# A change to a kernel

A Trainium2 kernel in Tile for eight cores. Each change is traced through the code before it is run; then its result is given, and at the end why.

## The inputs

From the reference program:

~~~python
kernel_name = 'mk_sandwich_d1_jaxref_r4_2019e7'
~~~

The reference program's inputs, by name, type and shape, before any split over the cores:

~~~text
L0_attn_x: bfloat16 [4, 1024, 512]
L0_attn_w_qkv: bfloat16 [1536, 512]
L0_attn_b_qkv: bfloat16 [1536]
L0_attn_w_out: bfloat16 [512, 512]
L0_attn_b_out: bfloat16 [512]
L0_ffn_router_weight: bfloat16 [8, 512]
L0_ffn_gate_up_proj: bfloat16 [8, 704, 512]
L0_ffn_down_proj: bfloat16 [8, 512, 352]
L0_ffn_sh_gate_w: bfloat16 [1408, 512]
L0_ffn_sh_up_w: bfloat16 [1408, 512]
L0_ffn_sh_down_w: bfloat16 [512, 1408]
L0_ffn_shared_gate_w: bfloat16 [1, 512]
~~~

## The kernel

This version passes the check below. Parts that the changes do not touch are left out, as marked.

~~~python
import math
import ml_dtypes
import numpy as np
from concourse import bass, mybir
from concourse.libnrt import PhysicalAddress, get_dma_mask_from_physical, logical_to_physical_core_id
ALL = ("core_a", "core_b", "hbm")
BF = mybir.dt.bfloat16
HF = mybir.dt.float16
F32 = mybir.dt.float32
U32 = mybir.dt.uint32
I32 = mybir.dt.int32
ACT = mybir.ActivationFunctionType
ALU = mybir.AluOpType
AX = mybir.AxisListType
RG = [list(range(8))]
EPS = 1e-5
CAP = 160
NQ = 8 * CAP // 128
NO = 7
EARLY = 7
ROW = 516
FAR = 1 << 20
def input_shard_spec():
    return {
        "L0_attn_x": (("core_a", "core_b"), "hbm", None),
        "L0_ffn_gate_up_proj": (ALL, None, None),
        "L0_ffn_down_proj": (ALL, None, None),
        "L0_ffn_sh_gate_w": (ALL, None),
        "L0_ffn_sh_up_w": (ALL, None),
        "L0_ffn_sh_down_w": (ALL, None),
    }
def _consts():
    n_h = 16
    start = 2.0 ** (-(2.0 ** (-(math.log2(n_h) - 3))))
    slope = np.array([start ** (i + 1) for i in range(n_h)], dtype=np.float64)
    lam = np.exp(-slope)
    pos = np.arange(128, dtype=np.float64)
    diff = pos[None, :] - pos[:, None]
    mask = np.zeros((128, 4, 4, 128))
    qdec = np.zeros((128, 4, 128))
    lamn = np.zeros((128, 4, 4, 32))
    kdec = np.zeros((128, 16))
    for g in range(4):
        for j in range(4):
            h = 4 * g + j
            mask[:, j, g, :] = np.where(diff >= 0, lam[h] ** np.maximum(diff, 0), 0.0)
            qdec[32 * j : 32 * j + 32, g, :] = lam[h] ** (pos + 1.0)
            kdec[:, h] = lam[h] ** (127.0 - pos)
            for n in range(4):
                lamn[32 * j : 32 * j + 32, n, g, :] = lam[h] ** (128.0 * n)
    hf = np.float16
    ident_h = np.eye(128).astype(hf)
    upper = (pos[:, None] < pos[None, :]).astype(hf)
    ones_h = np.ones((128, 128), hf)
    hfc = np.concatenate(
        [ident_h, qdec.reshape(128, 512).astype(hf), upper, ones_h, mask.reshape(128, 2048).astype(hf)], axis=1
    )
    bfc = np.eye(128).astype(ml_dtypes.bfloat16)
    odd = np.zeros((128, 8))
    odd[:, 1::2] = 1.0
    iota8 = np.tile(np.arange(8.0), (128, 1))
    e = np.arange(8)
    tri = np.tile(((e[None, :] < e[:, None]) * 128.0).reshape(1, 64), (128, 1))
    thr = np.tile(CAP + np.arange(4) * 128.0, (128, 1))
    jv = np.tile(np.arange(8.0) * 128.0, (128, 1))
    first = np.tile(np.arange(8.0) * CAP, (128, 1))
    late = np.tile(128.0 * NQ - CAP - CAP * np.arange(8.0), (128, 1))
    fc = np.concatenate([lamn.reshape(128, 512), kdec, odd, iota8, tri, thr, jv, first, late], axis=1).astype(np.float32)
    pair = (np.arange(2)[None, :, None] * 512 + np.arange(4)[None, None, :] * 128 + np.arange(128)[:, None, None])
    pair = pair.reshape(128, 8).astype(np.uint32)
    init = np.zeros((128, ROW // 2), np.uint32)
    init[:, 256] = FAR
    return hfc, bfc, fc, pair, init
def kernel(tc, ins, outs):
    nc = tc.nc
    PE = mybir.EngineType.PE
    out = outs[0]
    x = ins["L0_attn_x"]
    hfc_np, bfc_np, fc_np, pair_np, init_np = _consts()
    hfc_d = nc.inline_tensor(hfc_np, name="hfc")
    bfc_d = nc.inline_tensor(bfc_np, name="bfc")
    fc_d = nc.inline_tensor(fc_np, name="fc")
    pair_d = nc.inline_tensor(pair_np, name="pairc")
    init_d = nc.inline_tensor(init_np, name="initc")
    hS = nc.dram_tensor("hS", [(NQ + NO) * 128, ROW], HF)
    yD = nc.dram_tensor("yD", [1024, 512], BF)
    with (
        tc.sbuf_pool(name="per", bufs=1) as per,
        tc.sbuf_pool(name="wk", bufs=2) as wk,
        tc.psum_pool(name="ps", bufs=4) as ps,
    ):
        att_cm = tc.sbuf_pool(name="att", bufs=1)
        att = att_cm.__enter__()
        pid = nc.vector.partition_id()
        def psum(shape, dt, name):
            return ps.tile(shape, dt, tag="ps", name=name)
        def psum2(shape, dt, name):
            return ps.tile(shape, dt, tag="sc", name=name)
        order = tc.manual_schedule()
        order.__enter__()
        xs = per.tile([128, 4, 512], BF, tag="xs", name="xs")
        xv = x[:, :, :].rearrange("a (t p) h -> p (a t) h", p=128)
        nc.sync.dma_start(out=xs[:, 0:1], in_=xv[:, 0:1])
        nc.scalar.dma_start(out=xs[:, 1:2], in_=xv[:, 1:2])
        nc.sync.dma_start(out=xs[:, 2:4], in_=xv[:, 2:4])
        hfc = per.tile([128, 2944], HF, name="hfc_s")
        nc.scalar.dma_start(out=hfc[:, 0:128], in_=hfc_d[:, 0:128])
        b12 = att.tile([12, 128], BF, name="b12")
        nc.scalar.dma_start(out=b12[:], in_=ins["L0_attn_b_qkv"][:].rearrange("(a b) -> a b", a=12))
        bfc = per.tile([128, 128], BF, name="bfc_s")
        nc.scalar.dma_start(out=bfc[:], in_=bfc_d[:, :])
        wqkv = per.tile([128, 4, 1536], BF, tag="wqkv", name="wqkv")
        for part in (1, 2, 0):
            sl = slice(part * 512, part * 512 + 512)
            nc.sync.dma_start_transpose(out=wqkv[:, :, sl], in_=ins["L0_attn_w_qkv"][sl, :])
        vbias = att.tile([128, 512], BF, name="vbias")
        nc.sync.dma_start(out=vbias[:], in_=ins["L0_attn_b_qkv"][1024:1536].unsqueeze(0).broadcast_to([128, 512]))
        fc = per.tile([128, 512 + 16 + 8 + 8 + 64 + 4 + 8 + 8 + 8], F32, name="fc_s")
        nc.sync.dma_start(out=fc[:], in_=fc_d[:, :])
        m_gu = att.tile([128, 4, 2, 176], BF, name="m_gu")
        nc.sync.dma_start_transpose(out=m_gu[:, :, 0, :], in_=ins["L0_ffn_sh_gate_w"][:, :])
        nc.sync.dma_start_transpose(out=m_gu[:, :, 1, :], in_=ins["L0_ffn_sh_up_w"][:, :])
        m_egu = att.tile([128, 4, 704], BF, name="m_egu")
        nc.sync.dma_start_transpose(out=m_egu[:], in_=ins["L0_ffn_gate_up_proj"][0, :, :])
        nc.sync.dma_start(out=hfc[:, 896:2944], in_=hfc_d[:, 896:2944])
        m_sd = per.tile([128, 11, 64], BF, name="m_sd")
        nc.sync.dma_start_transpose(out=m_sd[:], in_=ins["L0_ffn_sh_down_w"][:, :])
        wout = att.tile([128, 4, 512], BF, name="wout")
        nc.sync.dma_start_transpose(out=wout[:], in_=ins["L0_attn_w_out"][:, :])
        nc.sync.dma_start(out=hfc[:, 128:896], in_=hfc_d[:, 128:896])
        rwn = att.tile([9, 512], BF, name="rwn")
        nc.sync.dma_start(out=rwn[0:8, :], in_=ins["L0_ffn_router_weight"][:, :])
        nc.sync.dma_start(out=rwn[8:9, :], in_=ins["L0_ffn_shared_gate_w"][:, :])
        obias = att.tile([1, 512], BF, name="obias")
        nc.sync.dma_start(out=obias[:], in_=ins["L0_attn_b_out"][:].rearrange("(a b) -> a b", a=1))
        pairt = per.tile([128, 8], U32, name="pairt")
        nc.sync.dma_start(out=pairt[:], in_=pair_d[:, :])
        initt = att.tile([128, ROW // 2], U32, name="initt")
        nc.sync.dma_start(out=initt[:], in_=init_d[:, :])
        ednat = att.tile([128, 4, 352], BF, name="ednat")
        nc.sync.dma_start(
            out=ednat[:], in_=ins["L0_ffn_down_proj"][0, :, :].rearrange("(a p) i -> p a i", p=128)
        )
        nc.sync.dma_start(
            out=hS[:, :].rearrange("(j p) r -> p j r", p=128),
            in_=initt[:].bitcast(HF).unsqueeze(1).broadcast_to([128, NQ + NO, ROW]),
        )
        ident = hfc[:, 0:128]
        qdec = hfc[:, 128:640].rearrange("p (g c) -> p g c", g=4)
        upper = hfc[:, 640:768]
        ones_h = hfc[:, 768:896]
        mask = hfc[:, 896:2944].rearrange("p (a b) -> p a b", a=4)
        lamn = fc[:, 0:512]
        kdec = fc[:, 512:528]
        oddt = fc[:, 528:536]
        iota8 = fc[:, 536:544]
        tri = fc[:, 544:608].rearrange("p (a b) -> p a b", a=8)
        thr = fc[:, 608:612]
        jv = fc[:, 612:620]
        first = fc[:, 620:628]
        late = fc[:, 628:636]
        neghalf = per.tile([128, 4], F32, name="neghalf")
        nc.gpsimd.memset(neghalf[:], -0.5)
        ones = per.tile([1, 128], BF, name="ones")
        nc.gpsimd.memset(ones[:], 1.0)
        bd = att.tile([128, 4, 4, 128], HF, name="bd")
        nc.gpsimd.memset(bd[:], 0.0)
        sloc = att.tile([128, 5, 128], F32, name="sloc")
        nc.gpsimd.memset(sloc[:, 0, :], 0.0)
# ... lines 170 to 173 left out
        a_gu = per.tile([128, 8, 8, 176], BF, name="a_gu")
        a_egu = per.tile([128, 8, 4, 704], BF, name="a_egu")
        a_ed = per.tile([128, 8, 3, 512], BF, name="a_ed")
        a_st = per.tile([128, 8, 128], HF, name="a_st")
        m_st = per.tile([128, 128], HF, name="m_st")
        def rstd_of(var, rstd, k):
            ve = wk.tile([128, k], F32, tag=f"ve{k}", name="ve")
            nc.vector.tensor_scalar_add(ve[:], var, EPS)
            nc.gpsimd.tensor_tensor(out=rstd, in0=ve[:], in1=neghalf[:, 0:k], op=ALU.pow)
        def stats(src, mv):
            st = wk.tile([128, 6], F32, tag="st", name="st", bufs=4)
            nc.vector.bn_stats(out=st[:], in_=src)
            nc.vector.bn_aggr(out=mv, in_=st[:])
        u = per.tile([128, 4, 512], HF, name="u")
        sh2 = per.tile([128, 4], F32, name="sh2")
        hT = per.tile([128, 4, 512], HF, name="hT")
        rw_s = per.tile([128, 4, 16], BF, name="rw_s")
        gate = per.tile([128, 4], F32, name="gate")
        posu = per.tile([128, 2, 4], U32, name="posu")
        ej = per.tile([1, 16], I32, name="ej")
        if True:
            zk = att.tile([128, 2 * 4 * ROW], HF, tag="zk", name="zk")
            zT = zk[:, 0:2048].rearrange("p (a b) -> p a b", a=4)
            kd = zk[:, 2048:4096].rearrange("p (a b) -> p a b", a=4)
            mv1 = att.tile([128, 4, 2], F32, name="mv1")
            rs1 = att.tile([128, 4], F32, name="rs1")
            zs = []
            def znorm(t):
                z = wk.tile([128, 512], HF, tag="z", name="z", bufs=4)
                nc.vector.tensor_scalar(
                    out=z[:], in0=xs[:, t, :], scalar1=mv1[:, t, 0:1], scalar2=rs1[:, t : t + 1],
                    op0=ALU.subtract, op1=ALU.mult,
                )
                zs.append(z)
# ... lines 208 to 224 left out
            def bcast(k, dst, src, pattern, cc=cc, sems=sems):
                inc = cc.remote_dma_broadcast_einops(dst, src, remote_sem=sems[k], repeat=pattern)
                cc.wait_inc(sems[k], inc, acquire=[dst])
            bt = psum2([128, 12], BF, "bt")
            nc.tensor.transpose(bt[:], b12[:], bfc[0:12, 0:12])
            bcol = att.tile([128, 12], F32, name="bcol")
            nc.scalar.copy(bcol[:], bt[:])
            def ztrans(t):
                tp = psum([128, 4, 128], HF, "tp")
                for hc in range(4):
                    nc.tensor.transpose(tp[:, hc, :], zs[t][:, hc * 128 : hc * 128 + 128], ident)
                if t < 3:
                    nc.scalar.copy(zT[:, :, t * 128 : t * 128 + 128], tp[:])
                else:
                    nc.vector.tensor_copy(zT[:, :, t * 128 : t * 128 + 128], tp[:])
            qT = att.tile([128, 4, 512], HF, name="qT")
            qdT = att.tile([128, 4, 512], HF, name="qdT")
            kT = att.tile([128, 4, 512], HF, name="kT")
            vv = att.tile([128, 4, 512], HF, name="vv")
            def kproj(g, half):
                ts = slice(half * 256, half * 256 + 256)
                pk = psum2([128, 256], F32, "pk")
                for hc in range(4):
                    nc.tensor.matmul(
                        pk[:], wqkv[:, hc, 512 + g * 128 : 640 + g * 128], zT[:, hc, ts], start=hc == 0, stop=hc == 3
                    )
                nc.scalar.activation(kT[:, g, ts], pk[:], ACT.Identity, bias=bcol[:, 4 + g : 5 + g])
# ... lines 252 to 261 left out
            def vproj(t):
                pv = psum([128, 512], F32, "pv")
                for hc in range(4):
                    nc.tensor.matmul(
                        pv[:], zT[:, hc, t * 128 : t * 128 + 128], wqkv[:, hc, 1024:1536], start=hc == 0, stop=hc == 3
                    )
                nc.vector.tensor_tensor(out=vv[:, t, :], in0=pv[:], in1=vbias[:], op=ALU.add)
            def kdecay(n):
                tk = psum2([128, 16, 32], HF, "tk")
                for g in range(4):
                    nc.tensor.transpose(
                        tk[:, 4 * g : 4 * g + 4, :].rearrange("p a b -> p (a b)"), kT[:, g, n * 128 : n * 128 + 128], ident
                    )
                nc.vector.tensor_tensor(
                    out=kd[:, n, :].rearrange("p (h d) -> p h d", h=16),
                    in0=tk[:],
                    in1=kdec.unsqueeze(2).broadcast_to([128, 16, 32]),
                    op=ALU.mult,
                )
            def qproj(g, half):
                ts = slice(half * 256, half * 256 + 256)
                pq = psum([128, 256], F32, "pq")
                for hc in range(4):
                    nc.tensor.matmul(
                        pq[:], wqkv[:, hc, g * 128 : g * 128 + 128], zT[:, hc, ts], start=hc == 0, stop=hc == 3
                    )
                nc.scalar.activation(qT[:, g, ts], pq[:], ACT.Identity, bias=bcol[:, g : g + 1])
            def qdecay(half):
                ts = slice(half * 256, half * 256 + 256)
                for g in range(4):
                    nc.vector.tensor_tensor(
                        out=qdT[:, g, ts].rearrange("p (n c) -> p n c", n=2),
                        in0=qT[:, g, ts].rearrange("p (n c) -> p n c", n=2),
                        in1=qdec[:, g : g + 1, :].broadcast_to([128, 2, 128]),
                        op=ALU.mult,
                    )
            par = att.tile([128, 1], F32, name="par")
            nc.vector.tensor_copy(par[:], oddt[:, bass.ds(pid, 1)])
            lamp = att.tile([128, 512], HF, name="lamp")
            nc.vector.tensor_scalar_mul(lamp[:], lamn, par[:])
            tmps = {}
            def uproj(n):
                up = psum([128, 4, 32], F32, "up")
                for h in range(16):
                    hs = slice(h * 32, h * 32 + 32)
                    j = h % 4
                    nc.tensor.matmul(up[32 * j : 32 * j + 32, h // 4, :], kd[:, n, hs], vv[:, n, hs], start=True, stop=True)
                upv = up[:].rearrange("p g d -> p (g d)")
                if n:
                    nc.vector.tensor_add(sloc[:, n + 1, :] if n < 3 else m_st[:], tmps[n][:], upv)
                else:
                    nc.vector.tensor_copy(sloc[:, 1, :], upv)
            def decay(n):
                tmps[n] = wk.tile([128, 128], F32, tag="stmp", name="stmp")
                nc.vector.tensor_mul(tmps[n][:], sloc[:, n, :], lamn[:, 128:256])
# ... lines 317 to 329 left out
            mvo = att.tile([128, 4, 2], F32, name="mvo")
            r2 = att.tile([128, 4], F32, name="r2")
            r3 = att.tile([128, 4], F32, name="r3")
            raws = {}
            sTms, oaccs, aTs, pos_ = {}, {}, {}, {}
            def fill(bank, k):
                for _ in range(k):
                    nc.tensor.matmul(bank, wout[:, 0, 0:128], wout[:, 0, :], start=True, stop=True, skip_group_check=True)
            def mask_mul(n, j):
                eng = nc.gpsimd if n == 2 and j == 2 or n == 1 and j == 3 else nc.vector
                src = raws[n, j][:] if (n, j) in raws else scs[n][j][:].rearrange("p g c -> p (g c)")
                eng.tensor_tensor(out=sTms[n][:, j, :], in0=src, in1=mask[:, j, :], op=ALU.mult)
            def raw_copy(n, j):
                raw = raws[n, j] = att.tile([128, 512], HF, tag="raw", name="raw", bufs=8)
                nc.scalar.copy(raw[:], scs[n][j][:].rearrange("p g c -> p (g c)"))
            scs = {}
            def scores(n, direct=False, copies=True):
                cs = slice(n * 128, n * 128 + 128)
                if n < 2:
                    sTm = sTms[n] = att.tile([128, 4, 512], HF, name=f"sTm{n}")
                else:
                    if n == 2:
                        sTms["late"] = per.tile([128, 2, 4, 512], HF, tag="wqkv", name="sTm_late")
                    sTm = sTms[n] = sTms["late"][:, n - 2]
                sc = scs[n] = [psum2([128, 4, 128], F32, f"sc{j}") for j in range(4)]
                for j in range(4):
# ... lines 356 to 358 left out
                for j in range(4 if copies else 0):
                    src = sc[j][:].rearrange("p g c -> p (g c)")
                    if direct and j == 0:
                        nc.vector.tensor_tensor(out=sTm[:, j, :], in0=src, in1=mask[:, j, :], op=ALU.mult)
                    else:
                        raw_copy(n, j)
                        mask_mul(n, j)
            def intra_bank(n, k):
                oaccs[n] = psum([128, 4, 128], F32, "oacc")
                fill(oaccs[n][:].rearrange("p g c -> p (g c)"), k)
# ... lines 369 to 382 left out
            def states():
                carry = att.tile([128, 4, 128], HF, name="carry")
                nc.vector.tensor_tensor(
                    out=carry[:], in0=a_st[:, bass.ds(pid & 6, 1), :].broadcast_to([128, 4, 128]),
                    in1=lamp[:].rearrange("p (n f) -> p n f", n=4), op=ALU.mult,
                )
                tot = att.tile([128, 4, 128], HF, name="tot")
# ... lines 390 to 395 left out
            def inter(n):
                cs = slice(n * 128, n * 128 + 128)
                for g in range(4):
                    nc.tensor.matmul(
                        oaccs[n][:, g, :], bd[:, n, g, :], qdT[:, g, cs], start=False, stop=g == 3, skip_group_check=True
                    )
            def inter_copy(n):
                aT = aTs[n] = att.tile([128, 4, 128], HF, tag="aT", name="aT", bufs=2)
                nc.scalar.copy(aT[:], oaccs[n][:])
            sto = {}
            def po_bank(t, k):
                po = pos_[t] = psum([128, 512], F32, "po") if t < 2 else psum2([128, 512], F32, "po")
                fill(po[:], k)
            def proj(t, k=0):
                if t not in pos_:
                    po_bank(t, k)
                po = pos_[t]
                nc.tensor.matmul(po[:], ones[:], obias[:], start=True, stop=False)
                for g in range(4):
                    nc.tensor.matmul(po[:], aTs[t][:, g, :], wout[:, g, :], start=False, stop=g == 3)
            def rsqrt(dst, var):
                rstd_of(var, dst, 1)
            def bs_o(t):
                sto[t] = wk.tile([128, 6], F32, tag="st", name="st", bufs=4)
                nc.vector.bn_stats(out=sto[t][:], in_=pos_[t][:])
            def ag_o(t):
                nc.vector.bn_aggr(out=mvo[:, t, :], in_=sto[t][:])
                rsqrt(r2[:, t : t + 1], mvo[:, t, 1:2])
            su = att.tile([128, 4], F32, name="su")
            ssu = att.tile([128, 4], F32, name="ssu")
            mu = att.tile([128, 4], F32, name="mu")
            m2 = att.tile([128, 4], F32, name="m2")
            def mk_u(t):
                nc.vector.scalar_tensor_tensor(
                    out=u[:, t, :], in0=pos_[t][:], scalar=r2[:, t : t + 1], in1=xs[:, t, :],
                    op0=ALU.mult, op1=ALU.add, accum_out=su[:, t : t + 1],
                )
                sq = wk.tile([128, 512], HF, tag="z", name="sq", bufs=4)
                nc.scalar.activation(
                    sq[:], u[:, t, :], ACT.Square, scale=512.0 ** -0.5, accum_out=ssu[:, t : t + 1]
                )
            def mean_u(t):
                c = slice(t, t + 1)
                nc.vector.tensor_scalar_mul(mu[:, c], su[:, c], 1.0 / 512)
                nc.vector.tensor_scalar(
                    out=m2[:, c], in0=mu[:, c], scalar1=mu[:, c], scalar2=EPS, op0=ALU.mult, op1=ALU.subtract
                )
            def var_u(t):
                c = slice(t, t + 1)
                nc.vector.tensor_sub(m2[:, c], ssu[:, c], m2[:, c])
                nc.gpsimd.tensor_tensor(out=r3[:, c], in0=m2[:, c], in1=neghalf[:, c], op=ALU.pow)
            def norm(t):
                nc.vector.tensor_scalar(
                    out=hrow[:, 0, t, 0:512], in0=u[:, t, :], scalar1=mu[:, t : t + 1], scalar2=r3[:, t : t + 1],
                    op0=ALU.subtract, op1=ALU.mult,
                )
            def htrans(t, both=False):
                tp2 = psum([128, 4, 128], HF, "tp2")
                for hc in range(4):
                    nc.tensor.transpose(tp2[:, hc, :], hrow[:, 0, t, hc * 128 : hc * 128 + 128], ident)
                m = 2 if both else 4
                nc.scalar.copy(hT[:, 0:m, t * 128 : t * 128 + 128], tp2[:, 0:m])
                if both:
                    nc.vector.tensor_copy(hT[:, m:4, t * 128 : t * 128 + 128], tp2[:, m:4])
            def fill_ps(k):
                fill(psum([128, 512], F32, "idle")[:], k)
# ... lines 462 to 464 left out
            def gu_mm(half, b, mid=None, bank=psum2):
                if not acts:
                    acts.append(per.tile([128, 11, 512], BF, tag="wqkv", name="act"))
# ... lines 468 to 478 left out
            def gu_post(half, b):
                ts = slice(half * 256, half * 256 + 256)
                pg, pu = gus[half, b]
                sg = gu_silu(half, b)
                nc.vector.tensor_mul(acts[0][:, b, ts], pu[:], sg[:])
            def gu_silu(half, b):
                if (half, b) not in sgs:
                    if not half or b < EARLY:
                        sg = wk.tile([128, 256], BF, tag="sg", name="sg", bufs=2)
                    else:
                        sg = ffn.tile([128, 256], BF, tag="sg", name="sg", bufs=4)
                    sgs[half, b] = sg
                    nc.scalar.activation(sg[:], gus[half, b][0][:], ACT.Silu)
                return sgs[half, b]
            def gu_evac(half, b):
                pg, pu = gus[half, b]
                sg = gus[half, b] = att.tile([128, 2, 256], BF, tag="raw", name="sgu", bufs=8)
                nc.scalar.activation(sg[:, 0], pg[:], ACT.Silu)
                nc.scalar.copy(sg[:, 1], pu[:])
            def gu_mul(half, b):
                ts = slice(half * 256, half * 256 + 256)
                sg = gus[half, b]
                nc.vector.tensor_mul(acts[0][:, b, ts], sg[:, 0], sg[:, 1])
            def shared_gu(half, lo, hi):
                for b in range(lo, hi):
                    gu_mm(half, b)
                    gu_post(half, b)
            m_eds = []
            def own_down(b):
                if not b:
                    m_eds.append(per.tile([128, 3, 512], BF, tag="xs", name="m_ed"))
                m_ed = m_eds[0]
                lo = (0, 128, 224)[b]
                td = psum([128, 4, 128], BF, "td")
                for a in range(4):
                    nc.tensor.transpose(td[:, a, :], ednat[:, a, lo : lo + 128], bfc[:])
                nc.scalar.copy(m_ed[:, b, :], td[:].rearrange("p a b -> p (a b)"))
                if b == 2:
                    nc.vector.memset(m_ed[0:32, 2, :], 0.0)
            def router_w():
                rT = psum([128, 4, 16], BF, "rT")
                for hc in range(4):
                    nc.tensor.transpose(rT[:, hc, 0:9], rwn[:, hc * 128 : hc * 128 + 128], bfc[0:9, 0:9])
                nc.scalar.copy(rw_s[:, :, 0:9], rT[:, :, 0:9])
            hrow_t = att.tile([128, 2 * 4 * ROW], HF, tag="zk", name="hrow")
# ... lines 524 to 585 left out
            ag_o(2)
            htrans(1)
            proj(3, 1)
            mk_u(2)
            mean_u(2)
            bs_o(3)
            ag_o(3)
            var_u(2)
            gu_mm(0, 0)
            gu_evac(0, 0)
            mk_u(3)
            mean_u(3)
            norm(2)
            gu_mm(0, 1)
            gu_evac(0, 1)
            gu_mm(0, 2)
            htrans(2)
            var_u(3)
            gu_evac(0, 2)
            lg = psum([128, 4, 16], F32, "lg")
            ls = att.tile([128, 4, 16], F32, name="ls")
            mx = att.tile([128, 4, 8], F32, name="mx")
            mi = att.tile([128, 4, 8], U32, name="mi")
            def logits(lo, hi):
                for t in range(lo, hi):
                    for hc in range(4):
                        nc.tensor.matmul(
                            lg[:, t, 0:9], hT[:, hc, t * 128 : t * 128 + 128], rw_s[:, hc, 0:9],
                            start=hc == 0, stop=hc == 3,
                        )
            def picks(lo, hi):
                nc.vector.tensor_copy(ls[:, lo:hi, 0:8], lg[:, lo:hi, 0:8])
                for t in range(lo, hi):
                    nc.vector.max(out=mx[:, t, :], in_=ls[:, t, 0:8])
                for t in range(lo, hi):
                    nc.vector.max_index(out=mi[:, t, :], in_max=mx[:, t, :], in_values=ls[:, t, 0:8])
            oh = att.tile([128, 2, 4, 8], F32, name="oh")
            ms = att.tile([128, 4, 8], HF, name="ms")
            rkf = att.tile([128, 4, 8], F32, name="rkf")
            base2 = att.tile([128, 8], F32, name="base2")
            cmp_ = att.tile([128, 8, 4], F32, name="cmp_")
            ntl = att.tile([128, 8], F32, name="ntl")
            cs_ = att.tile([128, 8, 9], F32, name="cs_")
            nc.gpsimd.tensor_copy(cs_[:, :, 8:9], late.unsqueeze(2))
            base = att.tile([128, 8], F32, name="base")
            slot = att.tile([128, 4, 8], F32, name="slot")
            prod = att.tile([128, 2, 4, 8], F32, name="prod")
            def bc48(v):
                return v.unsqueeze(1).broadcast_to([128, 4, 8])
            norm(3)
            htrans(3)
            logits(0, 3)
            picks(0, 3)
            gu_mm(0, 3, lambda: logits(3, 4))
            for t in range(4):
                nc.gpsimd.tensor_copy(hrow[:, 1, t, 0:512], hrow[:, 0, t, 0:512])
            picks(3, 4)
            dm = att.tile([128, 4], F32, name="dm")
            th = att.tile([128, 4], F32, name="th")
            nc.vector.tensor_sub(dm[:], mx[:, :, 0], mx[:, :, 1])
            nc.scalar.activation(th[:], dm[:], ACT.Tanh, scale=0.5)
            gth = att.tile([128, 4], F32, name="gth")
            nc.scalar.activation(gth[:], lg[:, :, 8], ACT.Tanh, scale=0.5)
            nc.vector.tensor_tensor(
                out=oh[:],
                in0=iota8.unsqueeze(1).unsqueeze(1).broadcast_to([128, 2, 4, 8]),
                in1=mi[:, :, 0:2].rearrange("p t k -> p k t").unsqueeze(3).broadcast_to([128, 2, 4, 8]),
                op=ALU.is_equal,
            )
            nc.vector.tensor_add(ms[:], oh[:, 0], oh[:, 1])
            rk = psum([128, 8, 8], F32, "rk")
            rkv = rk[:].rearrange("p a b -> p (a b)")
            msv = ms[:].rearrange("p a b -> p (a b)")
            tt = psum([128, 8], F32, "tt")
            def ranks():
                for t in range(4):
                    nc.tensor.matmul(tt[:], ones_h, ms[:, t, :], start=t == 0, stop=t == 3)
                nc.tensor.matmul(rkv[:, 0:32], upper, msv, start=True, stop=False, skip_group_check=True)
                for q in range(1, 4):
                    nc.tensor.matmul(
                        rkv[:, 8 * q : 32], ones_h, msv[:, 0 : 32 - 8 * q], start=False, stop=q == 3, skip_group_check=True
                    )
            for k, half in enumerate((0.5, -0.5)):
                nc.vector.tensor_scalar(
                    out=hrow[:, k, :, 514:516], in0=th[:].unsqueeze(2).broadcast_to([128, 4, 2]), scalar1=half, scalar2=0.5,
                    op0=ALU.mult, op1=ALU.add,
                )
            gu_mm(0, 4, ranks)
            gu_evac(0, 3)
            for b in range(4, 6):
                gu_evac(0, b)
                if b < 5:
                    gu_mm(0, b + 1)
            nc.vector.tensor_tensor(
                out=cmp_[:], in0=tt[:].unsqueeze(2).broadcast_to([128, 8, 4]),
                in1=thr.unsqueeze(1).broadcast_to([128, 8, 4]), op=ALU.is_gt,
            )
            nc.vector.tensor_reduce(out=ntl[:], in_=cmp_[:], axis=AX.X, op=ALU.add)
            nc.vector.tensor_tensor(out=rkf[:], in0=rk[:, 0:4, :], in1=bc48(first), op=ALU.add)
            nc.vector.tensor_tensor(out=cs_[:, :, 0:8], in0=tri, in1=ntl[:].unsqueeze(1).broadcast_to([128, 8, 8]), op=ALU.mult)
            nc.vector.tensor_reduce(out=base2[:], in_=cs_[:], axis=AX.X, op=ALU.add)
            nc.vector.scalar_tensor_tensor(
                out=slot[:], in0=rk[:, 0:4, :], scalar=CAP - 0.5, in1=bc48(base2[:]), op0=ALU.is_gt, op1=ALU.mult
            )
            nc.vector.tensor_add(slot[:], slot[:], rkf[:])
            nc.vector.tensor_tensor(
                out=prod[:].rearrange("p k t e -> p k (t e)"),
                in0=oh[:].rearrange("p k t e -> p k (t e)"),
                in1=slot[:].rearrange("p t e -> p (t e)").unsqueeze(1).broadcast_to([128, 2, 32]),
                op=ALU.mult,
            )
            with nc.allow_low_precision(reason="one integer and seven zeros"):
                nc.vector.tensor_reduce(
                    out=posu[:].rearrange("p k t -> p (k t)"), in_=prod[:].rearrange("p k t e -> p (k t) e"),
                    axis=AX.X, op=ALU.add,
                )
            scat = []
            for t in range(4):
                for k in range(2):
                    i = nc.gpsimd.indirect_dma_start(
                        out=hS[:, :],
                        out_offset=bass.IndirectOffsetOnAxis(ap=posu[:, k, t : t + 1], axis=0),
                        in_=hrow[:, k, t, :],
                        in_offset=None,
                    )
                    for p in scat:
                        tc.declare_no_dep(i.ins, p.ins, reason="slots are unique")
                    scat.append(i)
            ende = att.tile([1, 8], F32, name="ende")
            ecmp = att.tile([1, 8, 8], F32, name="ecmp")
            ejf = att.tile([1, 16], F32, name="ejf")
            v = nc.vector
            small = [
                lambda: v.scalar_tensor_tensor(
                    out=sh2[:], in0=mvo[:, :, 0], scalar=-1.0, in1=r2[:], op0=ALU.mult, op1=ALU.mult
                ),
                lambda: v.tensor_scalar(out=gate[:], in0=gth[:], scalar1=0.5, scalar2=0.5, op0=ALU.mult, op1=ALU.add),
                lambda: v.tensor_sub(base[0:1], base2[0:1], late[0:1]),
                lambda: v.scalar_tensor_tensor(
                    out=ende[:], in0=ntl[0:1], scalar=128.0, in1=base[0:1], op0=ALU.mult, op1=ALU.add
                ),
                lambda: v.tensor_reduce(out=ejf[:, 8:9], in_=ntl[0:1], axis=AX.X, op=ALU.add),
                lambda: v.tensor_tensor(
                    out=ecmp[:], in0=ende[:].unsqueeze(1).broadcast_to([1, 8, 8]),
                    in1=jv[0:1].unsqueeze(2).broadcast_to([1, 8, 8]), op=ALU.is_le,
                ),
                lambda: v.tensor_reduce(out=ejf[:, 0:8], in_=ecmp[:], axis=AX.X, op=ALU.add),
                lambda: v.tensor_scalar_min(ejf[:, 0:8], ejf[:, 0:8], 7.0),
                lambda: v.tensor_copy(ej[:, 0:9], ejf[:, 0:9]),
            ]
            for b in range(6, 11):
                gu_mm(0, b)
                gu_evac(0, b)
                gu_mul(0, 2 * b - 12)
                gu_mul(0, 2 * b - 11)
                if 7 <= b < 10:
                    own_down(b - 7)
            for b in range(EARLY):
                gu_mm(1, b)
                if not b:
                    gu_mul(0, 10)
                gu_post(1, b)
                for f in small[2 * b : 2 * b + 2] if b < EARLY - 1 else small[2 * b :]:
                    f()
            order.__exit__(None, None, None)
        cc_cm.__exit__(None, None, None)
        att_cm.__exit__(None, None, None)
        ffn_cm = tc.sbuf_pool(name="ffn", bufs=1, reuse_waits="tile")
        ffn = ffn_cm.__enter__()
        a_sd = ffn.tile([128, 11, 8, 64], BF, name="a_sd")
        if True:
            act = acts[0]
            XT = ffn.tile([128, 4, NQ * 128], HF, name="XT")
            ids = ffn.tile([128, NQ, 4], HF, name="ids")
            wts = ffn.tile([128, NQ, 1], F32, name="wts")
            tick = ffn.tile([1, 4], HF, name="tick")
            parts = (0, 160, 640, 1280)
            slots = hS[0 : NQ * 128, 512:516].rearrange("(s q c) r -> q c s r", s=2, q=4)
            for q in range(3):
                lo, hi = parts[q : q + 2]
                nc.sync.dma_start_transpose(out=XT[:, :, lo:hi], in_=hS[lo:hi, 0:512])
            nc.sync.dma_start(
                out=ids[:, 0:8, :], in_=hS[0 : NQ * 128, 512:516].rearrange("(e c) r -> c e r", e=8)[0:128]
            )
            for q in range(4):
                nc.sync.dma_start(out=ids[32 * q : 32 * q + 32, 8:10, :], in_=slots[q, 128:160])
            _, (nlate,) = nc.values_load_multi_w_load_instructions(
                ej[0:1, 8:9], min_val=0, max_val=NO,
                skip_runtime_bounds_check_because="8 experts with at most 512 of 1024 pairs",
            )
            def segments(j):
                if j < 8:
                    return [(0, 128, j, 0)]
                return [(32 * q, 32, 4 * (j - 8) + q, 128) for q in range(4)]
            def expert_act(eg, eu):
                es = ffn.tile([128, 352], BF, tag="esl", name="es")
                nc.scalar.activation(es[:], eg[:], ACT.Silu)
                at = ffn.tile([128, 352], BF, tag="atl", name="at")
                nc.vector.tensor_mul(at[:], eu[:], es[:])
                return at
            aT2s = {}
            def gate_up(e):
                eg = psum2([128, 3, CAP], F32, "eg")
                eu = psum2([128, 3, CAP], F32, "eu")
                for dst, off in ((eg, 0), (eu, 352)):
                    for b, lo in enumerate((0, 128, 224)):
                        for hc in range(4):
                            nc.tensor.matmul(
                                dst[:, b, :], a_egu[:, e, hc, off + lo : off + lo + 128],
                                XT[:, hc, e * CAP : (e + 1) * CAP], start=hc == 0, stop=hc == 3,
                            )
                es = ffn.tile([128, 3, CAP], BF, tag="es", name="es", bufs=3)
                nc.scalar.activation(es[:], eg[:], ACT.Silu)
                aT2s[e] = ffn.tile([128, 3, CAP], BF, tag="aT2", name="aT2", bufs=8)
                nc.vector.tensor_mul(aT2s[e][:], eu[:], es[:])
            def at_transposed(at):
                ap_ = psum([128, 3, 128], BF, "ap_")
                for b, lo in enumerate((0, 128, 224)):
                    nc.tensor.transpose(ap_[:, b, :], at[:, lo : lo + 128], bfc[:])
                aT2 = ffn.tile([128, 3, 128], BF, tag="aT2l", name="aT2")
                nc.vector.tensor_copy(aT2[:], ap_[:])
                return aT2
            yscat = []
            Y = ffn.tile([128, 2, 4, 512], BF, name="Y")
            yv = yD[:, :].rearrange("(k t p) h -> p k t h", k=2, p=128)
            def store_y(py, id_col, wt, late="", bufs=6):
                ys = ffn.tile([128, 512], BF, tag="ys" + late, name="ys", bufs=bufs)
                nc.scalar.activation(ys[:], py[:], ACT.Identity, scale=wt)
                return nc.gpsimd.indirect_dma_start(
                    out=yD[:, :],
                    out_offset=bass.IndirectOffsetOnAxis(ap=id_col.bitcast(U32), axis=0),
                    in_=ys[:],
                    in_offset=None,
                    bounds_check=1023,
                    oob_is_err=False,
                )
            def down(j):
                py = psum([128, 512], F32, "py")
                for b in range(3):
                    for p0, m, e, c0 in segments(j):
                        nc.tensor.matmul(
                            py[p0 : p0 + m, :], aT2s[e][:, b, c0 : c0 + m], a_ed[:, e, b, :],
                            start=b == 0, stop=b == 2, skip_group_check=True,
                        )
                i = store_y(py, ids[:, j, 0:2], wts[:, j])
                for p in yscat:
                    tc.declare_no_dep(i.ins, p.ins, reason="pair rows are unique, and none of chunk 0 past the whole tiles")
                yscat.append(i)
            def late_tile(k):
                rows = slice((NQ + k) * 128, (NQ + k) * 128 + 128)
                _, (e,) = nc.values_load_multi_w_load_instructions(
                    ej[0:1, k : k + 1], engines=[PE], min_val=0, max_val=7,
                    skip_runtime_bounds_check_because="ej counts experts and is clamped to 7",
                )
                xr = ffn.tile([128, 512], HF, tag="xr", name="xr")
                nc.sync.dma_start(out=xr[:], in_=hS[rows, 0:512])
                idk = ffn.tile([128, 4], HF, tag="idk", name="idk")
                nc.sync.dma_start(out=idk[:], in_=hS[rows, 512:516])
                wk1 = ffn.tile([128, 1], F32, tag="wk1", name="wk1")
                nc.vector.tensor_copy(wk1[:], idk[:, 2:3])
                xp = psum([128, 4, 128], HF, "xp")
                for hc in range(4):
                    nc.tensor.transpose(xp[:, hc, :], xr[:, hc * 128 : hc * 128 + 128], ident)
                xt = ffn.tile([128, 4, 128], HF, tag="xt", name="xt")
                nc.vector.tensor_copy(xt[:], xp[:])
                eg = psum([128, 352], F32, "eg")
                eu = psum([128, 352], F32, "eu")
                for dst, lo in ((eg, 0), (eu, 352)):
                    for hc in range(4):
                        nc.tensor.matmul(
                            dst[:], xt[:, hc, :], a_egu[:, bass.ds(e, 1), hc, lo : lo + 352], start=hc == 0, stop=hc == 3
                        )
                aT2 = at_transposed(expert_act(eg, eu))
                py = psum([128, 512], F32, "py")
                for b in range(3):
                    nc.tensor.matmul(py[:], aT2[:, b, :], a_ed[:, bass.ds(e, 1), b, :], start=b == 0, stop=b == 2)
                store_y(py, idk[:, 0:2], wk1[:], "l", 1)
            pfs = {}
            def shared_down(t, lo=0, hi=11):
                if lo == 0:
                    pfs[t] = psum2([128, 512], F32, "pf")
                for b in range(lo, hi):
                    nc.tensor.matmul(
                        pfs[t][:], act[:, b, t * 128 : t * 128 + 128], a_sd[:, b].rearrange("p r k -> p (r k)"),
                        start=b == 0, stop=b == 10,
                    )
            def load_y():
                for t in range(1, 4):
                    nc.sync.dma_start(out=Y[:, :, t, :], in_=yv[:, :, t, :])
            def pair_sum(t):
                nc.vector.tensor_add(Y[:, 0, t], Y[:, 0, t], Y[:, 1, t])
            vs = {}
            def combine(t):
                vs[t] = ffn.tile([128, 512], F32, tag="v", name="v", bufs=2)
                nc.vector.scalar_tensor_tensor(
                    out=vs[t][:], in0=pfs[t][:], scalar=gate[:, t : t + 1], in1=Y[:, 0, t], op0=ALU.mult, op1=ALU.add
                )
            tail = tc.manual_schedule(engines={PE, mybir.EngineType.Activation, mybir.EngineType.DVE})
            tail.__enter__()
            if True:
                gate_up(0)
                for q in range(3):
                    nc.gpsimd.tensor_copy(tick[:, q : q + 1], XT[0:1, 0, parts[q] : parts[q] + 1])
                cc2 = tc.collective(replica_groups=RG, shared_outs=[a_ed[:], a_sd[:], tick[:]], sems=2)
                cc = cc2.__enter__()
                bcast(1, a_ed[:], m_eds[0][:], "R p a k -> S p R a k", cc, cc.sems)
                bcast(0, a_sd[:], m_sd[:], "R p a k -> S p a R k", cc, cc.sems)
                cc2.__exit__(None, None, None)
                for j in range(1, 8):
                    gate_up(j)
                    if 3 <= j < 7:
                        nc.scalar.activation(u[:, j - 3, :], u[:, j - 3, :], ACT.Identity, bias=sh2[:, j - 3 : j - 2])
                nc.vector.tensor_copy(wts[:], ids[:, :, 2:3])
                for j in range(NQ):
                    down(j)
                    if j == 7:
                        i = nc.sync.dma_start(out=Y[:, :, 0, :], in_=yv[:, :, 0, :])
                        yscat.append(i)
                load_y()
                shared_down(0)
                shared_down(1, 0, 2)
            with tc.If(nlate > 0):
                for k in range(NO):
                    if k == 0:
                        late_tile(0)
                    else:
                        with tc.If(nlate > k):
                            late_tile(k)
                load_y()
        a_out = a_egu[:].rearrange("p a b c -> p (a b c)")[:, 0:16384].rearrange("p (t r h) -> p t r h", t=4, r=8)
        with tc.collective(replica_groups=RG, shared_outs=[a_out], sems=9) as cc:
            sems = cc.sems
            ov = out[:, :, :].rearrange("b (s t p) h -> t p (b s) h", s=2, p=128)
            mv4 = ffn.tile([128, 4, 2], F32, name="mv4")
            r4 = ffn.tile([128, 4], F32, name="r4")
            sty = {}
            def bs_y(t):
                sty[t] = wk.tile([128, 6], F32, tag="st", name="st", bufs=4)
                nc.vector.bn_stats(out=sty[t][:], in_=vs[t][:])
            def ag_y(t):
                nc.vector.bn_aggr(out=mv4[:, t, :], in_=sty[t][:])
                rstd_of(mv4[:, t, 1:2], r4[:, t : t + 1], 1)
            nm4 = ffn.tile([128, 4], F32, name="nm4")
            fny = {}
            def norm_y(t):
                fns = fny[t] = [ffn.tile([128, 256], HF, tag=f"fn{part}", name="fn", bufs=2) for part in range(2)]
                nc.vector.scalar_tensor_tensor(
                    out=nm4[:, t : t + 1], in0=mv4[:, t, 0:1], scalar=-1.0, in1=r4[:, t : t + 1], op0=ALU.mult, op1=ALU.mult
                )
                for part in range(2):
                    cs = slice(part * 256, (part + 1) * 256)
                    nc.scalar.activation(
                        fns[part][:], vs[t][:, cs], ACT.Identity, bias=nm4[:, t : t + 1], scale=r4[:, t : t + 1]
                    )
            def emit(t, between=None):
                for part in range(2):
                    cs = slice(part * 256, part * 256 + 256)
                    if part and between:
                        between()
                    nc.vector.tensor_add(a_out[:, t, 0, cs], fny[t][part][:], u[:, t, cs])
                    for arm in tc.SwitchCoreId([mybir.EngineType.Pool, mybir.EngineType.SP]):
                        rank = arm.logical % 8
                        chip = [
                            logical_to_physical_core_id(arm.logical - rank + r, arm.node_id_4, trn_type="TRN2")
                            for r in range(8)
                        ]
                        if rank:
                            pa = PhysicalAddress.from_phys(chip[0], node_id=arm.node_id_4)
                            send = cc.remote_dma(
                                a_out[:, t, rank, cs], a_out[:, t, 0, cs], remote_sem=sems[2 * t + part], pid=pa.pnc,
                                routing_id=pa.rid, dma_engine_mask=get_dma_mask_from_physical(chip[rank], chip[0]),
                                local_sem=sems[8],
                            )
                            for p in [egu_sent.ins, *cc.barrier_signals]:
                                tc.declare_no_dep(send.ins, p, reason="the sum that is sent has waited for it")
                            if t == 3 and part == 1:
                                n = get_dma_mask_from_physical(chip[rank], chip[0]).bit_count()
                                cc.wait_inc(sems[8], 8 * n, acquire_for_writing=[a_out[:, :, 0]], block_collective=True)
                        else:
                            if t == 0 and part == 0:
                                cc.wait_entry_barrier(synchronizes=[a_out[:, :, 1:8]])
                            inc = sum(get_dma_mask_from_physical(c, chip[0]).bit_count() for c in chip[1:])
                            cc.wait_inc(sems[2 * t + part], inc, acquire=[a_out[:, t, 1:8, cs]])
                            nc.sync.dma_start(out=ov[t, :, :, cs], in_=a_out[:, t, :, cs])
            if True:
                def late_mm(i):
                    if EARLY + i < 11:
                        gu_mm(1, EARLY + i, bank=psum)
                        gu_silu(1, EARLY + i)
                def late_post(i):
                    if EARLY + i < 11:
                        gu_post(1, EARLY + i)
                shared_down(1, 2)
                late_mm(0)
                pair_sum(0)
                combine(0)
                bs_y(0)
                ag_y(0)
                late_mm(1)
                late_post(0)
                late_post(1)
                pair_sum(1)
                shared_down(2, 0, EARLY)
                norm_y(0)
                combine(1)
                emit(0, lambda: bs_y(1))
                late_mm(2)
                late_mm(3)
                ag_y(1)
                late_post(2)
                pair_sum(2)
                late_post(3)
                norm_y(1)
                shared_down(2, EARLY)
                emit(1, lambda: combine(2))
                bs_y(2)
                ag_y(2)
                pair_sum(3)
                norm_y(2)
                shared_down(3)
                combine(3)
                emit(2, lambda: bs_y(3))
                ag_y(3)
                norm_y(3)
                emit(3)
        tail.__exit__(None, None, None)
        ffn_cm.__exit__(None, None, None)
~~~

## The check

Each version is built for the chip and then run in the instruction-level simulator with its race detector on. The run must end, and the outputs must be finite and agree with the reference within bounds. A version can fail by a data race, a semaphore race, a deadlock, NaN or inf, wrong values, a read of memory that it has not written, or a refusal by the build. The simulator fills memory that was never written with NaN and refuses most reads of bytes that still belong to an earlier tile. Tile gives a tile its slot at its first write; tiles of one tag take their slots in the order in which the code first writes them, while other ready work may be reordered; a deadlock over slots is found when the kernel is built.

## Change 1, to the kernel above

~~~diff
--- before.py
+++ after.py
@@ -15,6 +15,7 @@
 RG = [list(range(8))]
 EPS = 1e-5
 CAP = 160
+LIM = 132
 NQ = 8 * CAP // 128
 NO = 7
 EARLY = 7
@@ -61,10 +62,10 @@
     iota8 = np.tile(np.arange(8.0), (128, 1))
     e = np.arange(8)
     tri = np.tile(((e[None, :] < e[:, None]) * 128.0).reshape(1, 64), (128, 1))
-    thr = np.tile(CAP + np.arange(4) * 128.0, (128, 1))
+    thr = np.tile(LIM + np.arange(4) * 128.0, (128, 1))
     jv = np.tile(np.arange(8.0) * 128.0, (128, 1))
     first = np.tile(np.arange(8.0) * CAP, (128, 1))
-    late = np.tile(128.0 * NQ - CAP - CAP * np.arange(8.0), (128, 1))
+    late = np.tile(128.0 * NQ - LIM - CAP * np.arange(8.0), (128, 1))
     fc = np.concatenate([lamn.reshape(128, 512), kdec, odd, iota8, tri, thr, jv, first, late], axis=1).astype(np.float32)
     pair = (np.arange(2)[None, :, None] * 512 + np.arange(4)[None, None, :] * 128 + np.arange(128)[:, None, None])
     pair = pair.reshape(128, 8).astype(np.uint32)
@@ -685,7 +686,7 @@
             nc.vector.tensor_tensor(out=cs_[:, :, 0:8], in0=tri, in1=ntl[:].unsqueeze(1).broadcast_to([128, 8, 8]), op=ALU.mult)
             nc.vector.tensor_reduce(out=base2[:], in_=cs_[:], axis=AX.X, op=ALU.add)
             nc.vector.scalar_tensor_tensor(
-                out=slot[:], in0=rk[:, 0:4, :], scalar=CAP - 0.5, in1=bc48(base2[:]), op0=ALU.is_gt, op1=ALU.mult
+                out=slot[:], in0=rk[:, 0:4, :], scalar=LIM - 0.5, in1=bc48(base2[:]), op0=ALU.is_gt, op1=ALU.mult
             )
             nc.vector.tensor_add(slot[:], slot[:], rkf[:])
             nc.vector.tensor_tensor(
@@ -984,9 +985,9 @@
                 late_mm(1)
                 late_post(0)
                 late_post(1)
+                norm_y(0)
                 pair_sum(1)
                 shared_down(2, 0, EARLY)
-                norm_y(0)
                 combine(1)
                 emit(0, lambda: bs_y(1))
                 late_mm(2)
@@ -994,8 +995,8 @@
                 ag_y(1)
                 late_post(2)
                 pair_sum(2)
+                norm_y(1)
                 late_post(3)
-                norm_y(1)
                 shared_down(2, EARLY)
                 emit(1, lambda: combine(2))
                 bs_y(2)
~~~

### Trace

1. The hunks, in order.
 - `LIM = 132` is new beside `CAP = 160`.
 - `thr` starts at 132, and `late` subtracts 132 where it subtracted 160. Both keep their shapes in `fc`.
 - `slot` compares rank with `LIM - 0.5`, so indices into `hS` change.
 - `norm_y(0)` moves ahead of `pair_sum(1)` and `shared_down(2, 0, EARLY)`. It touches `nm4`, tags `fn0`/`fn1`, `vs[0]`, `r4`.
 - `norm_y(1)` moves ahead of `late_post(3)`.

2. Slots. `rkf` is rank + 160e. Rank 131 of expert 2 gives 451, with no base added. Rank 132 adds `base2` = 128·before + 1280 − 132 − 320, giving 1280 + 128·before. Rank 133 gives one more. The late region starts at row 128·NQ = 1280, so no collision arises and every slot stays unique, as the scatter's `declare_no_dep` needs.

3. Can the tile count pass `NO = 7`? Thresholds are 132, 260, 388, 516. An expert with 512 pairs has 3 tiles. For k experts holding T tiles, the least pair count is 133k + 128(T − k) = 128T + 5k. T = 8 needs over 1024 pairs. Seven experts with 133 need 931, so 7 is reachable and 8 is not. The bound `max_val=NO` and the `(NQ + NO) * 128` rows of `hS` both hold.

4. Which expert does late tile k get? `base` = `base2 - late` = 128·before, with the same `late`, so the 132 cancels. `ende` = 128·(before + own). For counts 140, 120, 135, `ende` = 128, 128, 256. Tile 0 counts no end ≤ 0, so expert 0. Tile 1 counts two ends ≤ 128, so expert 2. Correct.

5. Rows 132..159 of each expert are no longer scattered to. Are they unwritten? The DMA of `initt` covers all `NQ + NO` blocks with zero rows and id `FAR` = 1048576. `bounds_check=1023` with `oob_is_err=False` drops those rows in `store_y`. Finite zeros pass through the matmuls.

6. Chunk 0 of `yD` is read after `down(7)`, and `down(8)`, `down(9)` are declared independent of that read. `rkv` gives the t = 0 tokens only the `upper` term, so their ranks are at most 127. They lie in columns 0..127 of each expert, stored by `down(0..7)`. A limit under 128 would have broken this; 132 does not. The late `load_y` may therefore omit t = 0.

7. `nlate > 0` now becomes likely, since the mean count is 1024/8 = 128. In `late_tile`, `xr` and `idk` come from `hS[rows]`, `wk1` is copied from `idk[:, 2:3]`, and `e` selects in `a_egu` and `a_ed`. `eg` takes 352·4 = 1408 bytes, within one bank. `at_transposed` uses offsets 0, 128, 224, and `m_ed[0:32, 2, :]` is zeroed for the overlap. `store_y` has no declared independence here, so Tile orders it after earlier `yD` accesses.

8. The first `load_y()` stands before the If. Rows of late pairs in `yD` have then not been written by any printed line, so Y can receive the NaN fill. Does it get consumed? `pair_sum(1..3)` follow the If, which ends with `load_y()` again after the late stores. The same pieces of Y are overwritten, with tracked dependences. A core with `nlate` = 0 has no missing rows. No arithmetic takes the stale values; only the DMA copy touches them. Whether a copy alone is objected to is a remaining risk; some lines earlier in the kernel are left out.

9. `norm_y(0)` moved. Its inputs `mv4` and `r4` come from `ag_y(0)`, earlier in the code, and `vs[0]` from `combine(0)`. ACT order is still silu 7, silu 8, `norm_y(0)`, silu 9. On DVE one small op now precedes `pair_sum(1)`. It waits for GpSimd's pow, whose input `ve` DVE wrote earlier: no cycle.

10. `norm_y(1)` moved. `ag_y(1)` precedes it. `fn0`/`fn1` have 2 slots: t = 0 and t = 1 take them, and t = 2 still follows `emit(0)`. `late_post(3)` now follows on DVE, still before `shared_down(2, EARLY)` reads `act`. `sg` has four slots for b = 7..10, so silu 10 waits for no post to free its `sg` slot. Part of `gu_mm` is left out, but its calls keep their order.

11. `vs` has 2 slots; `combine(2)` in `emit(1)` needs `vs[0]` released, and `norm_y(0)` is still ahead of it. Closed.

12. Weighing: routing arithmetic, tile bound and reordering all close. The riskiest new access is the early `load_y()` over unwritten `yD` rows, closed for values by the second `load_y()` inside `tc.If(nlate > 0)`. The forecast is a pass, with doubt over that copy.

Verdict before the run: it passes the check (chance of passing: 68 in 100).

### Result

The version produced NaN or inf.

~~~text
concourse.bass_interp.WorkerFailure: Worker process crashed during simulation: 1 (exit code 1), 2 (exit code 1), 3 (exit code 1), 4 (exit code 1), 5 (exit code 1), 6 (exit code 1), 7 (exit code 1), 8 (exit code 1)
Worker 1 raised bass_rust.NonfiniteError: yD has 12288 nan elements, 9.375%
(The other workers' errors are in this exception's `raised`, and on stderr.)
~~~

## Trying a fix

Step 8 left this open: a copy alone is objected to. A `yv[:, :, t, :]` read spans 128·2·512 = 131072 elements, and 12288 is 9.375% of it: 24 rows of 512. Those pairs await the late stores when the first `load_y()` runs. Every piece must be read only after the `tc.If(nlate > 0)` block.

~~~diff
--- before.py
+++ after.py
@@ -903,5 +903,4 @@
                         i = nc.sync.dma_start(out=Y[:, :, 0, :], in_=yv[:, :, 0, :])
                         yscat.append(i)
-                load_y()
                 shared_down(0)
                 shared_down(1, 0, 2)
@@ -913,5 +912,5 @@
                         with tc.If(nlate > k):
                             late_tile(k)
-                load_y()
+            load_y()
         a_out = a_egu[:].rearrange("p a b c -> p (a b c)")[:, 0:16384].rearrange("p (t r h) -> p t r h", t=4, r=8)
         with tc.collective(replica_groups=RG, shared_outs=[a_out], sems=9) as cc:
~~~

One `load_y()` after the join serves both cases: with `nlate` of 0 the `down` stores have written every row, otherwise the late stores complete them first. The t = 0 read stays safe, since its ranks end at 127. No tile or byte is added. The new exposure is `late_tile` itself, whose register-indexed matmuls and scatters now execute past the former stop; a fault there would have been hidden. Its rows and tile bound close on paper, so a pass is likelier. Chance of passing: 82 in 100.

The patched version passed the check.

The run bears out that, under this check, no piece of `yD` may be read ahead of its late rows; the patched version was not run on a chip. "Every piece must be read only after the `tc.If(nlate > 0)` block" is too wide: piece 0 is still read after `down(7)`. The patch cures the fault, but loads 1 to 3 now wait for the If block even where `nlate` is 0. Writing all of `yD` beforehand would also serve.

## Why change 1 failed

The rule comes from the check as stated and from the message: a DMA that reads unwritten, NaN-filled elements is refused, even when its copy is overwritten before use. With `CAP = 160` the same early load passed, which implies that the checked inputs left no row of pieces 1 to 3 to the late tiles.

On a chip the discarded copy does no harm: only the checker objects.

The trace in hindsight. Step 8 reached the place but closed it for values only. It wrote "No arithmetic takes the stale values; only the DMA copy touches them", and took consumption by arithmetic as the test. The check as stated fails a read of memory not written, and `load_y` is a read of `yD`. Step 7 had already called `nlate > 0` likely, so the two steps together gave the failure before the run.

Step 8 also left open "Whether a copy alone is objected to", although the stated check had answered that. Step 12 then forecast a pass over that doubt.

The deciding steps 2, 3 and 6 hold, and the patched version's pass agrees with them: the late rows start at 1280, the tile bound stands, and piece 0 has no late rows. The run showed no second fault.

To carry over. When a threshold change sends more rows to a conditional late path, check each unconditional load ahead of that path for rows only the late path writes. Under this check a DMA that copies unwritten bytes fails even if its result is overwritten before use.
